# First group peeled out of the outer runtime loop, with the first-use wait conditions rewritten to match

A Trainium2 kernel in raw Bass, reviewed for correctness before it was run.

## The reference

~~~python
import numpy as np
import jax
import jax.numpy as jnp
def _softmax(x, axis=-1):
    return jax.nn.softmax(x, axis=axis)
def _gelu(x):
    return jax.nn.gelu(x, approximate=True)
def _silu(x):
    return jax.nn.silu(x)
def _sigmoid(x):
    return jax.nn.sigmoid(x)
def _layernorm(x, axis=-1, eps=1e-05):
    m = jnp.mean(x, axis=axis, keepdims=True)
    v = jnp.var(x, axis=axis, keepdims=True)
    return (x - m) / jnp.sqrt(v + eps)
def _scatter_add(tgt, idx, src, axis=0):
    return tgt.at[idx].add(src)
def _segment_sum(src, seg, n):
    return jax.ops.segment_sum(src, seg, n)
kernel_name = 'mk_rec_standalone_d1_rec_r8_078547'
def setup_inputs(seed: int=0):
    np.random.seed(seed)
    _w = jnp.asarray
    def _rec_inputs():
        import jax
        import jax.numpy as jnp
        _rk = jax.random.key(seed)
        r_inputs = -4.11716e-05 + 1 * jax.random.normal(jax.random.fold_in(_rk, 1), (2048, 64, 256), jnp.float32)
        return r_inputs
    r_inputs = _rec_inputs()
    def _L0_rec_setup():
        import jax, jax.numpy as jnp
        import numpy as np
        B, N, D = (1024, 64, 256)
        key = jax.random.key(seed)
        inputs = jax.random.normal(key, (B, N, D), dtype=jnp.float32)
        return {'inputs': inputs}
    _L0_rec_all = _L0_rec_setup()
    _L0_rec_in = {k: v for k, v in _L0_rec_all.items() if k in ()}
    del _L0_rec_all
    return {'r_inputs': r_inputs}
def reference(r_inputs):
    import jax
    import jax.numpy as jnp
    def _L0_rec_ref(inputs):
        import jax, jax.numpy as jnp
        import numpy as np
        B, N, D = (1024, 64, 256)
        Z = jnp.einsum('bnd,bmd->bnm', inputs, inputs)
        n = inputs.shape[1]
        li, lj = jnp.tril_indices(n, k=-1)
        return Z[:, li, lj]
    y = _L0_rec_ref(r_inputs)
    return y
_drawn_inputs = setup_inputs
def setup_inputs(seed=0):
    import zlib
    import numpy as np
    out = dict(_drawn_inputs(seed))
    spreads = {}
    factors = {}
    for name, (base, spread) in spreads.items():
        noise = np.random.default_rng([zlib.crc32(name.encode()), seed]).standard_normal(out[name].shape)
        drawn = base * np.exp(spread * noise) if base else spread * noise
        out[name] = jnp.asarray(drawn.astype(out[name].dtype))
    for name, factor in factors.items():
        out[name] = (out[name] * factor).astype(out[name].dtype)
    return out
~~~

## The kernel before

This version passed the check below.

~~~python
from contextlib import ExitStack
import concourse.bass as bass
from concourse import mybir
F32 = mybir.dt.float32
NOT_EQUAL = mybir.AluOpType.not_equal
PARTS = 128
HALF = PARTS // 2
BLOCK = 32
def first_column(i):
    return i * (i - 1) // 2
def gram_lower_triangle(nc: bass.Bass, x: bass.AP, y: bass.AP):
    BATCHES, ROWS, DIM = x.shape
    PACKED = y.shape[1]
    SIDES = 2
    RUN = DIM // 2
    KEPT = RUN // 2
    KSTEPS = KEPT // BLOCK
    PAIRS = 8
    SLOTS = PAIRS * (ROWS // BLOCK)
    GROUP_PAIRS = PARTS
    RING = 4
    TILES = GROUP_PAIRS // PAIRS
    QUARTETS = TILES // RING
    GROUPS = BATCHES // (SIDES * GROUP_PAIRS)
    PER_CHUNK = 4
    CHUNKS = ROWS // PER_CHUNK
    CHUNK_BANKS = 4
    CHUNKS_PER_TILE = CHUNKS // RING
    with ExitStack() as stack:
        def sbuf(name, shape):
            return stack.enter_context(nc.sbuf_tensor(name, shape, F32))
        def psum(name, shape):
            return stack.enter_context(nc.psum_tensor(name, shape, F32))
        def semaphore(name):
            return stack.enter_context(nc.semaphore(name))
        x_in = sbuf("x_in", [PARTS, RING, SIDES, SLOTS, RUN])
        x_turned = sbuf("x_turned", [PARTS, RING, SIDES * PAIRS, KSTEPS, ROWS])
        products = sbuf("products", [PARTS, ROWS, GROUP_PAIRS])
        packed_rows = sbuf("packed_rows", [PARTS, SIDES, PACKED])
        identity = sbuf("identity", [PARTS, PARTS])
        product_banks = [psum(f"product_bank{k}", [PARTS, PAIRS, ROWS]) for k in range(RING)]
        unpaired_banks = [psum(f"unpaired_bank{k}", [PARTS, PER_CHUNK, SIDES, ROWS]) for k in range(CHUNK_BANKS)]
        low_loaded = [semaphore(f"low_loaded{k}") for k in range(RING)]
        high_loaded = [semaphore(f"high_loaded{k}") for k in range(RING)]
        crossed = semaphore("crossed")
        turned = semaphore("turned")
        multiplied = semaphore("multiplied")
        kept = semaphore("kept")
        unpaired = semaphore("unpaired")
        packed = semaphore("packed")
        stored = semaphore("stored")
        zeroed = semaphore("zeroed")
        identity_ready = semaphore("identity_ready")
        block = stack.enter_context(nc.Block())
        def walk(engine, quartet):
            quartet(0, 0, None)
            with engine.Fori(0, GROUPS - 1) as group:
                with engine.Fori(1, QUARTETS) as q:
                    quartet(group, q, None)
                quartet(group + 1, 0, group)
            with engine.Fori(1, QUARTETS) as q:
                quartet(GROUPS - 1, q, None)
        def load_tile(engine, side, first, k, loaded):
            for d_half in range(2):
                at = side * HALF + d_half * BLOCK
                source = x[bass.ds(first, PAIRS), :, d_half * RUN:(d_half + 1) * RUN].rearrange(
                    "b (h r) d -> r (b h) d", r=BLOCK)
                engine.dma_start(x_in[at:at + BLOCK, k, side], source).then_inc(loaded[k], 16)
        def loads(engine, side, loaded):
            def quartet(group, q, last_group):
                n = group * QUARTETS + q
                for k in range(RING):
                    if not isinstance(n, int):
                        engine.wait_ge(turned, n * RING + k - RING + 1)
                    first = (group * SIDES + side) * GROUP_PAIRS + (q * RING + k) * PAIRS
                    load_tile(engine, side, first, k, loaded)
            walk(engine, quartet)
        @block.sync
        def _(sync):
            loads(sync, 0, low_loaded)
        @block.gpsimd
        def _(pool):
            nc.gpsimd.memset(identity[:], 0.0).then_inc(zeroed, 1)
            pool.wait_ge(zeroed, 1)
            nc.gpsimd.affine_select(
                out=identity[:], in_=identity[:], compare_op=NOT_EQUAL, fill=1.0, base=0, pattern=[[-1, PARTS]],
                channel_multiplier=1).then_inc(identity_ready, 1)
            loads(pool, 1, high_loaded)
        @block.scalar
        def _(act):
            def cross(n, k):
                act.wait_ge(low_loaded[k], (n + 1) * 32)
                nc.scalar.copy(x_in[HALF:PARTS, k, 0, :, 0:KEPT], x_in[0:HALF, k, 0, :, KEPT:RUN])
                act.wait_ge(high_loaded[k], (n + 1) * 32)
                nc.scalar.copy(x_in[0:HALF, k, 1, :, 0:KEPT], x_in[HALF:PARTS, k, 1, :, KEPT:RUN]).then_inc(crossed, 1)
            def pack(group, chunk):
                act.wait_ge(unpaired, group * CHUNKS + chunk + 1)
                for i in range(max(1, chunk * PER_CHUNK), (chunk + 1) * PER_CHUNK):
                    at = first_column(i)
                    last = nc.scalar.copy(packed_rows[:, :, at:at + i],
                                          unpaired_banks[chunk % CHUNK_BANKS][:, i % PER_CHUNK, :, 0:i])
                last.then_inc(packed, 1)
            def store(group):
                act.wait_ge(packed, (group + 1) * CHUNKS)
                for side in range(SIDES):
                    act.dma_start(y[bass.ds(group * (SIDES * GROUP_PAIRS) + side * GROUP_PAIRS, GROUP_PAIRS), :],
                                  packed_rows[:, side, :]).then_inc(stored, 16)
            def quartet(group, q, last_group):
                n = group * QUARTETS + q
                for k in range(RING):
                    cross(n, k)
                    if last_group is not None:
                        if k == 0:
                            act.wait_ge(stored, last_group * 32)
                        for chunk in range(k * CHUNKS_PER_TILE, (k + 1) * CHUNKS_PER_TILE):
                            pack(last_group, chunk)
                if last_group is not None:
                    store(last_group)
            walk(act, quartet)
            act.wait_ge(stored, (GROUPS - 1) * 32)
            for chunk in range(CHUNKS):
                pack(GROUPS - 1, chunk)
            store(GROUPS - 1)
            act.wait_ge(stored, GROUPS * 32)
        @block.vector
        def _(dve):
            def turn(n, k):
                dve.wait_ge(crossed, n * RING + k + 1)
                if not isinstance(n, int):
                    dve.wait_ge(multiplied, n * RING + k - RING + 1)
                for step in range(KSTEPS):
                    last = nc.vector.transpose(
                        x_turned[:, k, :, step, :],
                        x_in[:, k, :, :, step * BLOCK:(step + 1) * BLOCK].rearrange("p s r c -> p (s r) c"))
                last.then_inc(turned, 1)
            def keep(n, q, k):
                dve.wait_ge(multiplied, n * RING + k + 1)
                nc.vector.tensor_copy(products[:, :, bass.ds(q * (RING * PAIRS) + k * PAIRS, PAIRS)],
                                      product_banks[k][:].rearrange("p b i -> p i b")).then_inc(kept, 1)
            def quartet(group, q, last_group):
                n = group * QUARTETS + q
                for k in range(RING):
                    turn(n, k)
                    if last_group is None and k > 0:
                        keep(n, q, k - 1)
                if last_group is None:
                    keep(n, q, RING - 1)
                else:
                    dve.wait_ge(unpaired, (last_group + 1) * CHUNKS)
                    for k in range(RING):
                        keep(n, q, k)
            walk(dve, quartet)
        @block.tensor
        def _(pe):
            def multiply(n, k):
                pe.wait_ge(turned, n * RING + k + 1)
                if not isinstance(n, int):
                    pe.wait_ge(kept, n * RING + k - RING + 1)
                for pair in range(PAIRS):
                    for step in range(KSTEPS):
                        for side in range(SIDES):
                            rows = x_turned[:, k, side * PAIRS + pair, step, :]
                            last = nc.tensor.matmul(product_banks[k][side * HALF:(side + 1) * HALF, pair, :],
                                                    rows, rows, start=step == 0, stop=step == KSTEPS - 1)
                last.then_inc(multiplied, 1)
            def unpair(group, chunk):
                pe.wait_ge(packed, group * CHUNKS + max(0, chunk - CHUNK_BANKS + 1))
                for i in range(max(1, chunk * PER_CHUNK), (chunk + 1) * PER_CHUNK):
                    last = nc.tensor.transpose(
                        unpaired_banks[chunk % CHUNK_BANKS][:, i % PER_CHUNK].rearrange("p s j -> p (s j)"),
                        products[:, i, :], identity[:])
                last.then_inc(unpaired, 1)
            def quartet(group, q, last_group):
                n = group * QUARTETS + q
                for k in range(RING):
                    multiply(n, k)
                    if last_group is not None:
                        if k == 0:
                            pe.wait_ge(kept, (last_group + 1) * TILES)
                        for chunk in range(k * CHUNKS_PER_TILE, (k + 1) * CHUNKS_PER_TILE):
                            unpair(last_group, chunk)
            pe.wait_ge(identity_ready, 1)
            walk(pe, quartet)
            pe.wait_ge(kept, GROUPS * TILES)
            for chunk in range(CHUNKS):
                unpair(GROUPS - 1, chunk)
def kernel(r_inputs):
    import numpy as np
    from concourse import bacc
    from concourse.bass_utils import run_bass_kernel_spmd
    x = np.ascontiguousarray(r_inputs)
    batches, rows, _ = x.shape
    nc = bacc.Bacc("TRN2", target_bir_lowering=False, num_devices=1)
    x_dram = nc.dram_tensor("x_dram", x.shape, F32, kind="ExternalInput").ap()
    y_dram = nc.dram_tensor("y_dram", (batches, rows * (rows - 1) // 2), F32, kind="ExternalOutput").ap()
    gram_lower_triangle(nc, x_dram, y_dram)
    result = run_bass_kernel_spmd(nc, [{"x_dram": x}], core_ids=[0])
    return result.results[0]["y_dram"]
~~~

## The change

The change unrolls the first trip of the outer group loop, so that the tail of group 0 and the first quartet of group 1 are emitted with constant indices. Waits that group 0 can never need, such as waiting for zero stores or zero packed chunks, are then left out. Because the peeled quartet has a plain Python integer tile number that is not zero, the old test `not isinstance(n, int)` gives way to a helper that asks whether the value is the constant zero. Arithmetic, buffers and visiting order are meant to stay as they were.

~~~diff
--- before.py
+++ after.py
@@ -7,8 +7,10 @@
 HALF = PARTS // 2
 BLOCK = 32
 def first_column(i):
     return i * (i - 1) // 2
+def is_zero(value):
+    return isinstance(value, int) and value == 0
 def gram_lower_triangle(nc: bass.Bass, x: bass.AP, y: bass.AP):
     BATCHES, ROWS, DIM = x.shape
     PACKED = y.shape[1]
     SIDES = 2
@@ -53,9 +55,12 @@
         identity_ready = semaphore("identity_ready")
         block = stack.enter_context(nc.Block())
         def walk(engine, quartet):
             quartet(0, 0, None)
-            with engine.Fori(0, GROUPS - 1) as group:
+            with engine.Fori(1, QUARTETS) as q:
+                quartet(0, q, None)
+            quartet(1, 0, 0)
+            with engine.Fori(1, GROUPS - 1) as group:
                 with engine.Fori(1, QUARTETS) as q:
                     quartet(group, q, None)
                 quartet(group + 1, 0, group)
             with engine.Fori(1, QUARTETS) as q:
@@ -69,9 +74,9 @@
         def loads(engine, side, loaded):
             def quartet(group, q, last_group):
                 n = group * QUARTETS + q
                 for k in range(RING):
-                    if not isinstance(n, int):
+                    if not is_zero(n):
                         engine.wait_ge(turned, n * RING + k - RING + 1)
                     first = (group * SIDES + side) * GROUP_PAIRS + (q * RING + k) * PAIRS
                     load_tile(engine, side, first, k, loaded)
             walk(engine, quartet)
@@ -109,9 +114,9 @@
                 n = group * QUARTETS + q
                 for k in range(RING):
                     cross(n, k)
                     if last_group is not None:
-                        if k == 0:
+                        if k == 0 and not is_zero(last_group):
                             act.wait_ge(stored, last_group * 32)
                         for chunk in range(k * CHUNKS_PER_TILE, (k + 1) * CHUNKS_PER_TILE):
                             pack(last_group, chunk)
                 if last_group is not None:
@@ -125,9 +130,9 @@
         @block.vector
         def _(dve):
             def turn(n, k):
                 dve.wait_ge(crossed, n * RING + k + 1)
-                if not isinstance(n, int):
+                if not is_zero(n):
                     dve.wait_ge(multiplied, n * RING + k - RING + 1)
                 for step in range(KSTEPS):
                     last = nc.vector.transpose(
                         x_turned[:, k, :, step, :],
@@ -153,9 +158,9 @@
         @block.tensor
         def _(pe):
             def multiply(n, k):
                 pe.wait_ge(turned, n * RING + k + 1)
-                if not isinstance(n, int):
+                if not is_zero(n):
                     pe.wait_ge(kept, n * RING + k - RING + 1)
                 for pair in range(PAIRS):
                     for step in range(KSTEPS):
                         for side in range(SIDES):
@@ -163,9 +168,10 @@
                             last = nc.tensor.matmul(product_banks[k][side * HALF:(side + 1) * HALF, pair, :],
                                                     rows, rows, start=step == 0, stop=step == KSTEPS - 1)
                 last.then_inc(multiplied, 1)
             def unpair(group, chunk):
-                pe.wait_ge(packed, group * CHUNKS + max(0, chunk - CHUNK_BANKS + 1))
+                if not is_zero(group) or chunk >= CHUNK_BANKS:
+                    pe.wait_ge(packed, group * CHUNKS + max(0, chunk - CHUNK_BANKS + 1))
                 for i in range(max(1, chunk * PER_CHUNK), (chunk + 1) * PER_CHUNK):
                     last = nc.tensor.transpose(
                         unpaired_banks[chunk % CHUNK_BANKS][:, i % PER_CHUNK].rearrange("p s j -> p (s j)"),
                         products[:, i, :], identity[:])
~~~

## The check

The check is the build for the chip, then a run in the instruction-level simulator with its race detector on. The run must end, and the outputs must be finite and agree with the reference within bounds. The ways it can end:

A. it passes
B. a data race: two accesses to the same memory (SBUF, PSUM or DRAM) that nothing orders, a PSUM bank conflict among them
C. a semaphore race: a wait that different increments can meet, or an increment or clear that is not ordered with a wait and can change what the wait sees
D. deadlock or hang: instructions wait on each other for ever, whether the build finds the cycle, the simulator stops, or the run times out
E. NaN or inf turns up in an output or on the way
F. wrong values: finite, but they differ from the reference by more than the check allows
G. a read of memory that was never written or still holds another tile's data, or an access out of bounds
H. the build refuses the kernel: no space, an operand or instruction that the hardware rules do not allow, or a check of the builder such as low-precision accumulation
I. the chip stops the program with an error

## The review, before the run

The sizes are GROUPS = 8, QUARTETS = 4, RING = 4, TILES = 16, CHUNKS = 16 and CHUNK_BANKS = 4.

**Visiting order.** The new `walk` emits (0,0), then (0,1..3), then `quartet(1, 0, 0)`. Groups 1..6 follow in `Fori(1, GROUPS - 1)`, each ending in (group+1, 0, group), and then (7,1..3). That is 32 quartets in the old order. All five engines share `walk`, so their counts stay aligned.

**The riskiest place: ring waits in `quartet(1, 0, 0)`.** Here n = 1*4+0 = 4, a Python int. The old test would have dropped the wait; `is_zero(4)` is False, so it stays. All three ring sites were converted.
- Loads wait `turned >= 16+k-3 = 13+k`. `turn(3,k)` brings `turned` to 3*4+k+1 = 13+k.
- `turn(4,k)` waits `multiplied >= 13+k`, which is exactly `multiply(3,k)`.
- `multiply(4,k)` waits `kept >= 13+k`, which is exactly `keep(3,k)`, before overwriting `product_banks[k]`.

In `quartet(0, q, None)`, n is `0 + q`, a runtime expression rather than an int, so its waits remain. At q=1, k=0 the value is 1. An int plus a runtime value was already built by the final `quartet(GROUPS - 1, q, None)` loop.

**last_group = 0.** Every test for "no group" uses `is None` or `is not None`, so an integer 0 does not read as "no group". DVE still waits `unpaired >= 16` before refilling `products`, and PE still waits `kept >= 16` before unpairing.

**Waits removed.**
- `stored >= 0` for group 0: nothing has read `packed_rows` yet, so no order is lost. Group 1 waits for 32, which is both DMAs of `store(0)`.
- `packed >= 0` for group 0, chunks 0 to 3: this is the first use of each unpaired bank. Chunk 4 meets `chunk >= CHUNK_BANKS` and waits for 1, the release of bank 0. For runtime groups and group 7, `is_zero` is False, and chunks 0..3 wait `group*16`, covering the previous group's last four packs.

**x_in.** A load of (n,k) waits for the turn of (n-1,k). ACT's first copy into the other half waits for that new load through `low_loaded[k]`, so it also follows the DVE reads. Each load semaphore gets two +16 per tile and is awaited at (n+1)*32. The next pair is not issued until `turned`, which lies behind that wait, so no partial sum can satisfy it.

**stored.** Two increments of 16 per group are awaited only at multiples of 32. Group g+1 packs only after group g's stores, so neighbouring groups cannot mix.

**Deadlock.** In the peeled quartet, DVE performs turns 4.0 to 4.3, needing `multiplied` 13..16, all from quartet 3. It then waits for `unpaired >= 16`. PE interleaves multiplies with unpairs and needs `kept` up to 16, all supplied before that DVE wait. ACT packs four chunks after each cross, and chunk 4 needs only the first pack. No cycle exists.

**Same-engine order.** `store(0)` still waits `packed >= 16` before its DMAs read `packed_rows`. The straight-line boundary replaces one loop back edge. The instructions either side of it share no DVE or PE output that the same engine reads.

**PSUM and numerics.** Eight one-bank tensors, the matmul start flags and the fp32 data path are unchanged, so `has_written` behaviour is the same as in the passing version.

**Build.** There is one more `Fori` per engine, closed before the next opens. Static consecutive waits and constant `bass.ds` offsets already occur in the final drain and in the first quartet. `first` in the peeled loop stays within rows 32..255. The extra unrolled quartet is modest in code size.

The least trusted place is the mix of constant and runtime values in `n` at the peeled quartet. All three ring waits there give the exact producing count.

Chances: A 93%, B 2%, C 1%, D 1%, E 0.3%, F 0.7%, G 0.5%, H 1.3%, I 0.2%.

Forecast: A

## The result

The version passed the check.

## An earlier try

An earlier version of this change failed with a data race:

~~~text
RaceCondition: Single-core race (core 0)
WRITE(x_in) without proper synchronization with prior op READ(x_in) which is Activation instruction #25, but this WRITE is only synchronized with Activation instructions through #24. The current op is SDMA packets on HWDGE queue of SP (qSPDynamicHW) engines 0,1,2,3,4,5,6,7,8,9,10,11,12,13,14,15 (#32 on engine 0).
Prior Instruction I-775 : ACT TensorCopy wait:S[low_loaded0]>=R[Activation_tmp_772] out=[dt.float32@x_in_set+1048576:[[16384, 64], [128, 16], [1, 64]]] in=[dt.float32@x_in_set+64:[[16384, 64], [128, 16], [1, 64]]] 
Current Instruction I-133 :  SP DMACopy out=[dt.float32@x_in_set:[[16384, 32], [128, 16], [1, 128]]] in=[dt.float32@x_dram_set+4194304:[[256, 32], [8192, 16], [1, 128]]] queue=qSPDynamicHW mode=Copy oob_is_err=True cce_op=AluOpType.bypass single_packet=False ant_dge_precooked=True  update:S[low_loaded0]+=16
~~~

From that version to this one:

~~~diff
--- before.py
+++ after.py
@@ -8,6 +8,8 @@
 BLOCK = 32
 def first_column(i):
     return i * (i - 1) // 2
+def is_zero(value):
+    return isinstance(value, int) and value == 0
 def gram_lower_triangle(nc: bass.Bass, x: bass.AP, y: bass.AP):
     BATCHES, ROWS, DIM = x.shape
     PACKED = y.shape[1]
@@ -73,7 +75,7 @@
             def quartet(group, q, last_group):
                 n = group * QUARTETS + q
                 for k in range(RING):
-                    if not isinstance(n, int):
+                    if not is_zero(n):
                         engine.wait_ge(turned, n * RING + k - RING + 1)
                     first = (group * SIDES + side) * GROUP_PAIRS + (q * RING + k) * PAIRS
                     load_tile(engine, side, first, k, loaded)
@@ -113,7 +115,7 @@
                 for k in range(RING):
                     cross(n, k)
                     if last_group is not None:
-                        if k == 0 and not isinstance(last_group, int):
+                        if k == 0 and not is_zero(last_group):
                             act.wait_ge(stored, last_group * 32)
                         for chunk in range(k * CHUNKS_PER_TILE, (k + 1) * CHUNKS_PER_TILE):
                             pack(last_group, chunk)
@@ -129,7 +131,7 @@
         def _(dve):
             def turn(n, k):
                 dve.wait_ge(crossed, n * RING + k + 1)
-                if not isinstance(n, int):
+                if not is_zero(n):
                     dve.wait_ge(multiplied, n * RING + k - RING + 1)
                 for step in range(KSTEPS):
                     last = nc.vector.transpose(
@@ -157,7 +159,7 @@
         def _(pe):
             def multiply(n, k):
                 pe.wait_ge(turned, n * RING + k + 1)
-                if not isinstance(n, int):
+                if not is_zero(n):
                     pe.wait_ge(kept, n * RING + k - RING + 1)
                 for pair in range(PAIRS):
                     for step in range(KSTEPS):
@@ -167,7 +169,7 @@
                                                     rows, rows, start=step == 0, stop=step == KSTEPS - 1)
                 last.then_inc(multiplied, 1)
             def unpair(group, chunk):
-                if not isinstance(group, int) or group * CHUNKS + chunk >= CHUNK_BANKS:
+                if not is_zero(group) or chunk >= CHUNK_BANKS:
                     pe.wait_ge(packed, group * CHUNKS + max(0, chunk - CHUNK_BANKS + 1))
                 for i in range(max(1, chunk * PER_CHUNK), (chunk + 1) * PER_CHUNK):
                     last = nc.tensor.transpose(
~~~

## Which parts matter

Each of these was run through the same check:

- the change without its part at lines 57 to 57 (from `with engine.Fori(0, GROUPS - 1) as group:`) of the kernel before: passed the check
- the change without its part at lines 157 to 167 (from `if not isinstance(n, int):`) of the kernel before: passed the check

## Why

Peeling makes `quartet(1, 0, 0)` run with `n = group * QUARTETS + q` = 4, a plain Python int that is not the first use of any ring slot. Under the old test `not isinstance(n, int)`, such an `n` silently loses its ring wait. `is_zero(4)` is False, so the wait is emitted.

**x_in, decided by the earlier try.** That version peeled the loop but kept `isinstance` in `loads`, and the detector reported a race.
- The SP write has source offset 4194304. At 64*256 = 16384 elements per batch, that is batch 256, which is `first` for group 1, side 0, q = 0, k = 0. It is the first load of `quartet(1, 0, 0)`, and it carries no wait.
- The prior read copies partitions 0..63 to 64..127 at ring slot 0, the first copy of `cross(n, 0)`. Each tile has two ACT copies and a quartet has eight. Counting copies from one, #25 is the first copy of `cross(3, 0)`.
- SP's last wait before that load was in quartet 3 at k = 3, `turned >= 3*4+3-3 = 12`. `turn(2, 3)` supplies it after `crossed >= 12`, and that increment comes from copy #24. This matches "only synchronized with Activation instructions through #24".

In the present version the same load waits `turned >= 13`. `turn(3, 0)` supplies it after `crossed >= 13`, which the second copy of `cross(3, 0)`, #26, supplies. Copy #25 and DVE's transposes of the slot then come before the load.

The same wait protects the counts. `low_loaded[k]` gains 32 per tile and is awaited at `(n + 1) * 32`. The next pair of loads is issued only after `turned`, which lies behind that wait, so increments of tile 4 cannot fill the count for tile 3.

**product_banks.** `multiply(4, k)` waits `kept >= 13 + k`. The run without lines 157 to 167 put back `isinstance` here, so this wait vanished in the peeled quartet, and the run still passed. The reason is in DVE's order: `keep(n, q, RING - 1)` of quartet 3 precedes `turn(4, 0)`, and PE waits for `turned >= 17` before it writes. As the simulator orders DVE, the explicit wait is therefore redundant at this place. That run also restored the unconditional `packed` wait; the present version leaves it out for group 0's first four chunks and passes too, since any value meets `packed >= 0`.

**x_turned.** `turn(4, k)` waits `multiplied >= 13 + k`. By the code this too is already met, because `keep(3, 3, 3)` waits `multiplied >= 16` earlier on DVE. Putting back `isinstance` only here is not run.

**Waits left out.** For `last_group` 0 the line `k == 0 and not is_zero(last_group)` skips `stored >= 0`, which any value meets. For group 0 and chunks 0 to 3, `unpair` skips `packed >= 0`, equally empty. Chunk 4 still waits for 1, the release of bank 0. Group 7 in the final drain is an int but not zero, so it waits `packed >= 112` before it uses the banks again.

**The helper without the peel.** The run without the part at line 57 kept the old `walk` and passed. There the only int `n` is 0, so `is_zero` and the old test agree at the ring waits.

**Not settled.** The runs do not isolate the `loads` test from the `turn` test; only the race report singles out `loads`. Whether the peel saves time is not shown.

## On a chip

The runs show order only as the simulator models it; no run on a chip is shown. One increment stands for several instructions of an engine, as with `crossed` after two copies and `turned` after two transposes, so on a chip the earlier writes must have landed when the last one signals. That is an assumption about the engines, which the code does not enforce with a wait, and nothing shown measures it for this kernel.

## The review in hindsight

The forecast was right. The deciding step was "Here n = 1*4+0 = 4, a Python int. The old test would have dropped the wait; `is_zero(4)` is False, so it stays", followed by the count `turned >= 13+k` for the loads. The earlier try raced at exactly that place.

The review listed the three ring waits side by side, as if each carried the same weight. The run without lines 157 to 167 shows that the check passes without the `kept` wait in the peeled quartet. This could be read from `quartet` on DVE, where every `keep` of quartet 3 stands before `turn(4, 0)`. It does not touch the verdict, but together with the same reading of the wait in `turn(4, k)` it would have narrowed the least trusted place to `loads`, whose engines have no other wait that follows the readers of `x_in`.

## What to carry to other kernels

When a runtime loop is peeled, look for every test that uses "this index is a Python constant" to mean "this is the first use". A peeled trip can have a constant index that is not zero, and the wait it loses may be the only one that keeps a DMA off a buffer still being read. Work out the wait value for the peeled trip and follow it back to the last reader of the slot. Then ask whether another wait on the same engine already covers it, since some ring waits are redundant and others are not.
